# A change to a kernel

A Trainium2 kernel in raw Bass. Each change is traced through the code before it is run; then its result is given, and at the end why.

## The inputs

From the reference program:

~~~python
kernel_name = 'mk_recurrent_d2_jaxref_r8_4bae57'
~~~

The reference program's inputs, by name, type and shape:

~~~text
L0_attn_x: float32 [16, 512, 128]
L0_attn_Wq: float32 [128, 1024]
L0_attn_Wkv: float32 [128, 64]
L0_attn_null_kv: float32 [64]
L0_attn_Wout: float32 [1024, 128]
L0_ffn_w_gate: int32 [384, 128]
L0_ffn_w_up: int32 [384, 128]
L0_ffn_w_down: int32 [128, 384]
L1_attn_W_qkv: float32 [128, 384]
L1_attn_b_qkv: float32 [384]
L1_attn_W_proj: float32 [128, 128]
L1_attn_b_proj: float32 [128]
L1_ffn_Win: float32 [128, 64]
L1_ffn_bin_: float32 [64]
L1_ffn_W1: float32 [64, 16]
L1_ffn_b1: float32 [64, 16]
L1_ffn_W2: float32 [64, 16]
L1_ffn_b2: float32 [64]
L1_ffn_Wout: float32 [64, 128]
L1_ffn_bout: float32 [128]
~~~

## The kernel

This version passes the check below. Parts that the changes do not touch are left out, as marked.

~~~python
from contextlib import ExitStack
import numpy as np
import concourse.bass as bass
from concourse import mybir
F32 = mybir.dt.float32
F32R = mybir.dt.float32r
BF16 = mybir.dt.bfloat16
I32 = mybir.dt.int32
ALU = mybir.AluOpType
ACT = mybir.ActivationFunctionType
P = 128
B, T, D = 16, 512, 128
NB = T // P
H = 16
NG = 4
GH = H // NG
D0 = 64
D1 = D // H
HID = 384
NHID = HID // P
M1, IN1 = 64, 16
NE = M1 * IN1 // P
EPS = 1e-5
CHAIN = (10, 15)
RING = 8
NEG = -1e30
DEQ = 1.0 / 127.0
RES = {}
_at = 0
for _name, _n in [("ident", P), ("wkv", P), ("vs", P), ("maskq", T), ("maskk", P), ("onehot", NG * 32), ("lowmask", 2),
                  ("bqk", 2 * NG), ("bqk_low", 2 * NG), ("wv", P), ("bv", P), ("wp", P), ("bp", P), ("win", P),
                  ("bin", 1), ("w1", NE), ("b1", NE), ("w2", NE * 32), ("b2", 1), ("wo1", P), ("bout", P)]:
    RES[_name] = (_at, _at + _n)
    _at += _n
NRES = _at
STG = {"wq": (0, 1024), "qk": (1024, 2048), "sel": (2048, 3072), "exp": (3072, 4096)}
NSTG = 4096
ST2 = {"nullsel": (0, 1024), "null": (1024, 1088)}
NST2 = 1088
KOFF = (0, 512, 896, 1152)
SPANS = [(slice(P * kb, P * kb + P), slice(P * kb, T), slice(*o)) for kb, o in enumerate(((0, 512), (0, 384), (0, 256), (256, 512)))]
def kw(kb):
    return T - P * kb
ROOM = {"ln0": 2, "nx0": 1, "xt0": 2, "kv": 1, "vs": 1, "prep0": 2, "sm0": 0.42, "st0": 0.6, "gate": 1, "up": 1,
        "down": 3, "max0": 0.7, "mt0": 0.5, "av0": 1.2, "den": 0.88, "denc": 1, "lt": 3, "rt": 2.8, "norm": 2,
        "out0": 1, "ln1": 1.5, "nx1": 3, "xt1": 3, "prep1": 3, "v1": 2.4, "s1": 2, "ex": 1, "con": 1, "ffo": 2,
        "sm1": 2, "st1": 2, "max1": 0.6, "mt1": 1, "av1": 1, "tr": 1, "att": 2, "proj": 2}
UNTIL = 0.97
def room(stp):
    return ROOM[stp[0]] if stp[0] in ROOM else ROOM[f"{stp[0]}{stp[1]}"]
def width(stp):
    return (1, GH)[stp[1]] if stp[0] in ("st", "sm") else 0
def units(layer, *heads):
    return [(kind, layer, h, u) for u in range(3) for kind, h in heads]
def spread_over(a, b, until):
    at = []
    for which, steps, end in ((0, a, 1), (1, b, until)):
        t, total = 0, sum(room(stp) for stp in steps)
        for stp in steps:
            at.append((t / total * end, which, len(at), stp))
            t += room(stp)
    return [stp for *_, stp in sorted(at)]
def first_half():
    s = [("ln", 0), ("nx", 0), ("xt", 0), ("kv",), ("prep0", 0), ("prep0", 1), ("vs",), ("gate", 0), ("up", 0)]
    s += units(0, ("sm", 0))
    s += units(0, ("sm", 1)) + [("gate", 1), ("up", 1)] + units(0, ("sm", 2)) + [("gate", 2)] + units(0, ("sm", 3))
    s += [("max", 0, 0), ("up", 2), ("prep0", 2), ("mt", 0, 0), ("down",)]
    for g in range(NG):
        h, p, more = GH * g, GH * g // 2, g + 1 < NG
        a = units(0, ("st", h), ("st", h + 1)) + [("av0", p, 0), ("av0", p, 1)] + units(0, ("st", h + 2), ("st", h + 3))
        if more:
            b = [("prep0", p + 3)] + units(0, ("sm", h + 4)) + units(0, ("sm", h + 5))
            a = spread_over(a, b + units(0, ("sm", h + 6)) + units(0, ("sm", h + 7)), 1) + [("max", 0, g + 1)]
        s += a + [("av0", p + 1, 0), ("av0", p + 1, 1)]
        if more:
            s += [("mt", 0, g + 1)]
        if g + 2 < NG:
            s += [("prep0", p + 4)]
        s += [("den", g)]
    return s + [("denc",)]
def second_half():
    s = [("lt",), ("rt",), ("norm", 0)]
    for p in range(1, H // 2):
        s += [("norm", p), ("out0", p - 1)]
    s += [("out0", H // 2 - 1), ("ln", 1), ("nx", 1), ("xt", 1)]
    s += [("prep1", 0), ("v1",), ("s1",), ("ex", 0), ("ex", 1), ("sm", 1, 0, 0)]
    s += [("ex", 2), ("ex", 3), ("sm", 1, 0, 1), ("con", 0), ("ex", 4), ("ex", 5)]
    s += [("sm", 1, 0, 2), ("ex", 6), ("ex", 7)]
    s += [("max", 1, 0), ("con", 1), ("mt", 1, 0), ("prep1", 1), ("ffo",)]
    for g in range(NG):
        n, more = g + 1, g + 1 < NG
        if more:
            s += [("st", 1, g, 0), ("sm", 1, n, 0), ("sm", 1, n, 1), ("st", 1, g, 1), ("sm", 1, n, 2)]
            s += [("max", 1, n), ("st", 1, g, 2), ("mt", 1, n)]
        else:
            s += [("st", 1, g, 0), ("st", 1, g, 1), ("st", 1, g, 2)]
        if g + 2 < NG:
# ... lines 98 to 100 left out
def merged(first, second):
    order = spread_over(first, second, UNTIL)
    kept = []
    while order:
        stp = order.pop(0)
        kept.append(stp)
        if stp[0] in ("av0", "av1") and stp[2] == 0:
# ... lines 108 to 115 left out
    order = kept
    for one, other in ((("lt",), ("gate", 0)), (("out0", H // 2 - 1), ("down",)), (("out0", H // 2 - 1), ("den", 0)),
                       (("down",), ("ex", 0)), (("vs",), ("xt", 1)), (("xt", 0), ("nx", 1)), (("nx", 0), ("ln", 1)),
                       (("lt",), ("max", 0, 0)), (("proj",), ("denc",))):
        assert order.index(one) < order.index(other), (one, other)
    return order
SUMS = 7
def bank_plan(steps):
    uses, order = [0] * 8, {}
    turn = 0
    def take(name, bank=None):
        nonlocal turn
        if bank is None:
            bank, turn = turn % 7, turn + 1
        order[name] = (bank, uses[bank])
        uses[bank] += 1
    for st in steps:
        kind = st[0]
        if kind in ("st", "sm") and st[1] == 1:
            for j in range(GH):
                take(st + (j,))
        elif kind in ("st", "sm"):
            take(st)
        elif kind == "prep1":
            take(("prep1", "q", st[1]))
            take(("prep1", "k", st[1]))
        elif kind in ("den", "out0"):
            if st[1] == 0:
                take((kind,), SUMS)
        elif kind in ("av0", "av1"):
            if st[2] == 0:
                take(st[:2])
        elif kind not in ("ln", "nx", "max", "denc"):
            take(st)
    return order, uses
class Trip:
    def __init__(self, steps, full, banks, bank_filled, bank_drained):
        self.steps = steps
        self.unit, self.uses = bank_plan(steps)
        self.full, self.banks, self.bank_filled, self.bank_drained = full, banks, bank_filled, bank_drained
        self.missing = [0] * 8
    def _before(self, i, b):
        return 0 if isinstance(i, int) and i == 0 else i * self.full[b] - self.missing[b]
    def _plan(self, name):
        return self.unit[name[0] if isinstance(name[0], tuple) else name]
    def has(self, *name):
        return name in self.unit
    def bank(self, *name):
        return self.banks[self._plan(name)[0]]
    def filled(self, *name):
        return self.bank_filled[self._plan(name)[0]]
    def drained(self, *name):
        return self.bank_drained[self._plan(name)[0]]
    def nth(self, i, *name):
        b, k = self._plan(name)
        return self._before(i, b) + (k + 1)
    def after(self, i, *name):
        b, k = self._plan(name)
        return self._before(i, b) + (k + 2)
    def distinct(self, own, *names):
        last = {}
        for name in names:
            b, k = self.unit[name]
            if b != (self.unit[own][0] if own else None) and k >= self.unit[last.get(b, name)][1]:
                last[b] = name
        return last.values()
    def earlier(self, i, b):
        return self._before(i, b) + 1
def two_layers(nc, x_d, res_d, stg_d, st2_d, wout_d, wg_d, wu_d, wd_d, out_d):
    with ExitStack() as ctx:
        def sb(name, shape, dt=F32):
            return ctx.enter_context(nc.sbuf_tensor(name, shape, dt))
        def sem(name):
            return ctx.enter_context(nc.semaphore(name))
# ... lines 190 to 206 left out
        k_lead, k_rest = sb("k_lead", [P, T], F32R), sb("k_rest", [P, 2, T], F32R)
        v0, s_null = sb("v0", [P, NB, D0]), sb("s_null", [P, H, NB])
        q_rest, cut1 = sb("q_rest", [P, 2, T], F32R), sb("cut1", [P, T], F32R)
        q_two, q_max = sb("q_two", [P, RING, T], F32R), sb("q_max", [P, RING, T], F32R)
# ... lines 211 to 228 left out
        banks = [ctx.enter_context(nc.psum_tensor(f"bank{n}", [P, T], F32)) for n in range(8)]
# ... lines 230 to 232 left out
        def R(name):
            return res[:, RES[name][0]:RES[name][1]]
        ident = R("ident")
        counts = {}
        def counting(name, per, half=0, step=1, base=0):
            s = sem(name)
            counts[s.name] = per, half, step, base
            return s
        def count(i, s, n):
            per, half, step, base = counts[s.name]
            return i * (per * step) + (n + base - half * per) * step
# ... lines 244 to 251 left out
        lead_made = counting("lead0_made", 2 + H // 2), counting("lead1_made", 2 + 2 * NG, 1)
        parts_made = counting("parts0_made", NG), counting("parts1_made", NG, 1)
        q_top = [counting(f"q_top{n}", 5 * H // 8, 0, 16) for n in range(4)]
        q_rows = counting("q_rows", H, 0, 16)
# ... lines 256 to 261 left out
        passed = sem("passed")
# ... lines 263 to 268 left out
        for trip in trips:
            trip.missing = [n - k for n, k in zip(full, trips[0].uses)]
        lead_of = {}
# ... lines 272 to 278 left out
        def _(sp):
# ... lines 280 to 290 left out
            def trip_sp(i, trip):
                bank, filled, drained, nth, after, earlier = trip.bank, trip.filled, trip.drained, trip.nth, trip.after, trip.earlier
                for stp in trip.steps:
# ... lines 294 to 298 left out
                    elif kind == "lt":
                        sp.wait_ge(out_stored, count(i, out_stored, 0))
                        sp.sem_inc(passed, 1)
                        sp.dma_start(x1_t[:], xv[i - 1]).then_inc(x_reloaded, 16)
                    elif kind == "prep0":
                        p = stp[1]
                        r, made = 2 * p % RING, q_top[p % 4]
                        rest = q_rest[:, p % 2, :].bitcast(F32)
                        up, low = slice(0, D0), slice(D0, P)
                        sp.wait_ge(lead_made[0], count(i, lead_made[0], lead_of[stp]))
                        sp.sem_inc(passed, 1)
                        sp.dma_start(q_two[up, r, :].bitcast(F32), q_max[up, r, :].bitcast(F32)).then_inc(made, 16)
                        sp.dma_start(q_two[low, r + 1, :].bitcast(F32), q_max[low, r, :].bitcast(F32)).then_inc(made, 16)
                        sp.wait_ge(drained(stp), after(i, stp))
                        sp.sem_inc(passed, 1)
                        sp.dma_start(q_two[low, r, :].bitcast(F32), rest[up]).then_inc(made, 16)
                        sp.dma_start(q_two[up, r + 1, :].bitcast(F32), rest[low]).then_inc(made, 16)
                        sp.dma_start(q_max[low, r + 1, :].bitcast(F32), q_max[low, r, :].bitcast(F32)).then_inc(made, 16)
                    elif kind == "mt":
                        layer, g = stp[1:]
                        src = max_t[layer][:, g % 2, :].bitcast(F32)
                        sp.wait_ge(drained(stp), after(i, stp))
                        sp.sem_inc(passed, 1)
                        if layer == 0:
                            for j in range(GH):
                                r, top = (GH * g + j) % RING, (0 if j % 2 else D0)
                                sp.dma_start(q_max[top:top + 2, r, :].bitcast(F32), src[8 * j:8 * j + 8]).then_inc(q_rows, 16)
                        else:
                            for j in range(GH):
                                sp.dma_start(q1_st[32 * j + 24:32 * j + 26, g % 2, :].bitcast(F32),
                                             src[8 * j:8 * j + 8]).then_inc(q1_rows, 16)
                    elif kind == "proj":
                        sp.wait_ge(out_made, count(i, out_made, 1))
                        sp.sem_inc(passed, 1)
                        sp.dma_start(ov[i - 1], x1_t[:]).then_inc(out_stored, 16)
            trip_sp(0, trips[0])
            with sp.Fori(1, B) as i:
                trip_sp(i, trips[1])
            trip_sp(B, trips[2])
            sp.wait_ge(out_stored, 16 * (B + 1))
            sp.wait_ge(x_loaded, 16 * (B + 1))
        @block.gpsimd
        def _(pool):
            ones = v1[:, :, 0:H * (D1 + 1)].rearrange("p n (h c) -> p n h c", h=H)[:, :, :, D1]
            for b in range(8):
                pool.sem_inc(bank_drained[b], 1)
            pool.sem_inc(out_stored, 16)
            nc.gpsimd.memset(half_neg[:], -0.5).then_inc(setup_g, 1)
            nc.gpsimd.memset(q_max[:].bitcast(F32), 0.0).then_inc(setup_g, 1)
            nc.gpsimd.memset(k_rest[:].bitcast(F32), 0.0).then_inc(setup_g, 1)
            nc.gpsimd.memset(rt_in[:], 0.0).then_inc(setup_g, 1)
            nc.gpsimd.memset(v1[:], 0.0).then_inc(setup_g, 1)
            pool.wait_ge(setup_g, 5)
            nc.gpsimd.memset(k_rest[D0:D0 + 2, 0, :].bitcast(F32), -1.0).then_inc(setup_g, 1)
            pool.wait_ge(setup_g, 6)
            nc.gpsimd.memset(k_rest[0:2, 1, :].bitcast(F32), -1.0).then_inc(setup_g, 1)
# ... lines 355 to 357 left out
            def rstd_of(i, layer):
                pool.wait_ge(var_made[layer], count(i, var_made[layer], 1))
                nc.gpsimd.tensor_tensor(rstd[:], var_e[:], half_neg[:], ALU.pow).then_inc(rstd_made[layer], 1)
# ... lines 361 to 367 left out
        def _(act):
            def copy(out, in_):
                return nc.scalar.activation(out, in_, ACT.Copy)
# ... lines 371 to 373 left out
            def trip_act(i, trip):
                bank, filled, drained, nth, after, earlier = trip.bank, trip.filled, trip.drained, trip.nth, trip.after, trip.earlier
                for stp in trip.steps:
                    kind = stp[0]
                    if kind == "xt":
                        act.wait_ge(filled(stp), nth(i, stp))
                        ps = bank(stp)
                        copy(xf[:], ps[:])
                        copy(x_lead[stp[1]][:], ps[:]).then_inc(lead_made[stp[1]], 1)
                    elif kind == "kv":
                        act.wait_ge(filled(stp), nth(i, stp))
                        ps = bank(stp)
                        copy(k_lead[:], ps[:]).then_inc(lead_made[0], 1)
                    elif kind == "prep0":
                        act.wait_ge(filled(stp), nth(i, stp))
                        ps = bank(stp)
                        copy(q_max[:, 2 * stp[1] % RING, :], ps[:]).then_inc(lead_made[0], 1)
                    elif kind == "prep1":
                        g = stp[1]
                        for n, which in enumerate("qk"):
                            act.wait_ge(filled("prep1", which, g), nth(i, "prep1", which, g))
                            ps = bank("prep1", which, g)
                            if n == 1:
                                act.wait_ge(drained("prep1", "q", g), after(i, "prep1", "q", g))
                            elif g >= 1:
                                act.wait_ge(drained("prep1", "k", g - 1), after(i, "prep1", "k", g - 1))
                            nc.scalar.activation(cut1[:], ps[:], ACT.Identity,
                                                 scale=R("lowmask")[:, n:n + 1],
                                                 bias=R("bqk_low")[:, NG * n + g:NG * n + g + 1]).then_inc(lead_made[1], 1)
                    elif kind == "mt":
                        layer, g = stp[1:]
# ... lines 405 to 407 left out
                        if layer == 0:
# ... lines 409 to 411 left out
                            nc.scalar.activation(p_null[:, GH * g:GH * g + GH, :], p_arg[:, GH * g:GH * g + GH, :],
                                                                  ACT.Exp, scale=D0 ** -0.5).then_inc(p_null_made, 1)
                    elif kind == "st" and stp[1] == 0:
                        h, u = stp[2:]
# ... lines 416 to 420 left out
                        nc.scalar.activation(probs[0][:, h % GH, a:b], ps[:, 0:b - a], ACT.Exp,
                                             scale=float(D0) ** -0.5).then_inc(drained(stp), 1)
                    elif kind == "st":
                        g, u = stp[2:]
                        if u == 0 and g >= 1:
                            act.wait_ge(filled("av1", g - 1), nth(i, "av1", g - 1))
                        a, b = ((0, 512), (512, 896), (896, 1280))[u]
                        for j in range(GH):
# ... lines 429 to 433 left out
                    elif kind == "gate":
                        act.wait_ge(filled(stp), nth(i, stp))
                        ps = bank(stp)
                        if stp[1] >= 1:
                            act.wait_ge(drained("gate", stp[1] - 1), after(i, "gate", stp[1] - 1))
                        nc.scalar.activation(th[:], ps[:], ACT.Tanh, scale=0.5).then_inc(th_made[0], 1)
                    elif kind == "down":
# ... lines 441 to 443 left out
                    elif kind == "av0" and stp[2] == 1:
                        p = stp[1]
                        act.wait_ge(filled("av0", p), nth(i, "av0", p))
                        copy(o0[:, p, :], bank("av0", p)[:]).then_inc(drained("av0", p), 1)
                    elif kind == "denc":
                        if trip.has("proj"):
# ... lines 450 to 458 left out
                    elif kind == "s1":
                        act.wait_ge(filled(stp), nth(i, stp))
                        ps = bank(stp)
                        act.wait_ge(drained("prep1", "k", 0), after(i, "prep1", "k", 0))
                        nc.scalar.activation(s_parts, ps[:], ACT.Identity, bias=R("bin")).then_inc(lead_made[1], 1)
                    elif kind == "ex":
                        n = stp[1]
# ... lines 466 to 477 left out
                    elif kind == "av1" and stp[2] == 1:
                        g = stp[1]
                        act.wait_ge(filled("av1", g), nth(i, "av1", g))
                        copy(o1[:, g, :], bank("av1", g)[:]).then_inc(drained("av1", g), 1)
                    elif kind == "att":
                        act.wait_ge(filled(stp), nth(i, stp))
# ... lines 484 to 490 left out
        def _(dve):
# ... lines 492 to 494 left out
            def setup(ins):
                nonlocal n
                n += 1
                ins.then_inc(setup_b, 1)
                dve.wait_ge(setup_b, n)
            def stg(name):
                return stage[:, STG[name][0]:STG[name][1]]
            def cut_weights(lead, rest, full):
                setup(v.tensor_copy(lead, full))
                setup(v.tensor_tensor(rest, full, lead.bitcast(F32), ALU.subtract))
# ... lines 505 to 513 left out
                setup(v.tensor_reduce(R("vs")[:, D0 + h:D0 + h + 1], gated0[:, 0:D0], mybir.AxisListType.X, ALU.add))
# ... lines 515 to 523 left out
            def trip_dve(i, trip):
                bank, filled, drained, nth, after, earlier = trip.bank, trip.filled, trip.drained, trip.nth, trip.after, trip.earlier
                chained = [iter(range(1, n + 1)) for n in CHAIN]
                for stp in trip.steps:
# ... lines 528 to 551 left out
                    elif kind == "xt":
                        dve.wait_ge(lead_made[stp[1]], count(i, lead_made[stp[1]], lead_of[stp]))
                        ps = bank(stp)
                        v.tensor_tensor(x_rest[stp[1]][:], ps[:], x_lead[stp[1]][:].bitcast(F32),
                                        ALU.subtract).then_inc(drained(stp), 1)
                    elif kind == "kv":
                        dve.wait_ge(lead_made[0], count(i, lead_made[0], lead_of[stp]))
                        ps = bank(stp)
                        v.tensor_tensor(k_rest[0:D0, 0, :], ps[0:D0, :], k_lead[0:D0, :].bitcast(F32), ALU.subtract)
                        v.tensor_tensor(k_rest[D0:P, 1, :], ps[D0:P, :], k_lead[D0:P, :].bitcast(F32),
                                        ALU.subtract).then_inc(drained(stp), 1)
                    elif kind == "vs":
                        dve.wait_ge(filled(stp), nth(i, stp))
                        ps = bank(stp)[:].rearrange("p (n c) -> p n c", n=NB)
                        v.tensor_copy(v0[:], ps[:, :, 0:D0])
                        v.tensor_copy(s_null[:].rearrange("p h n -> p n h"), ps[:, :, D0:D0 + H]).then_inc(drained(stp), 1)
                    elif kind == "prep0":
                        p = stp[1]
                        dve.wait_ge(lead_made[0], count(i, lead_made[0], lead_of[stp]))
                        if p >= 2:
                            dve.wait_ge(q_top[p % 4 - 2], count(i, q_top[p % 4 - 2], 5 * ((p - 2) // 4 + 1)))
                        v.tensor_tensor(q_rest[:, p % 2, :], bank(stp)[:], q_max[:, 2 * p % RING, :].bitcast(F32),
                                        ALU.subtract).then_inc(drained(stp), 1)
                    elif kind == "prep1":
                        g = stp[1]
                        if g >= 2:
                            dve.wait_ge(drained("st", 1, g - 2, 2, GH - 1), after(i, "st", 1, g - 2, 2, GH - 1))
                        for n, (which, dst) in enumerate((("q", q1_st[:, g % 2, :]), ("k", k1_st[:, g % 2, :]))):
                            dve.wait_ge(lead_made[1], count(i, lead_made[1], lead_of[stp] - 1 + n))
                            v.scalar_tensor_tensor(dst, bank("prep1", which, g)[:], R("bqk")[:, NG * n + g:NG * n + g + 1],
                                                   cut1[:].bitcast(F32), ALU.add, ALU.subtract).then_inc(drained("prep1", which, g), 1)
                    elif kind == "sm":
                        layer, n, u = stp[1:]
                        for name, h in [(stp, n)] if layer == 0 else [(stp + (j,), GH * n + j) for j in range(GH)]:
                            dve.wait_ge(filled(name), nth(i, name))
                            ps = bank(name)
                            dve.sem_inc(passed, 1)
                            for qb in ((3,), (2, 0), (1,))[u]:
                                w, at = P * (qb + 1), (P if qb == 2 else 0)
                                last = v.tensor_tensor_reduce(ps[:, at:at + w], ps[:, at:at + w], R("maskq")[:, T - w:T], 1.0, -3e38,
                                                              ALU.add, ALU.max, rowmax[layer][:, h % GH, qb:qb + 1])
                            last.then_inc(drained(name), 1)
                    elif kind == "max":
                        layer, g = stp[1:]
                        name = ("sm", 0, GH * g + 3, 2) if layer == 0 else ("sm", 1, g, 2, GH - 1)
                        dve.wait_ge(drained(*name), after(i, *name))
                        if layer == 0:
                            sn = s_null[:, GH * g:GH * g + GH, :]
                            v.tensor_tensor(rowmax[layer][:], rowmax[layer][:], sn, ALU.max).then_inc(dve_chain[layer], 1)
                            dve.wait_ge(dve_chain[layer], count(i, dve_chain[layer], next(chained[layer])))
                            v.tensor_tensor(p_arg[:, GH * g:GH * g + GH, :], sn, rowmax[layer][:],
                                            ALU.subtract).then_inc(p_arg_made, 1)
                        mp = max_parts[layer][:, g % 2, :].rearrange("p (h c n) -> p h c n", c=2, h=GH)
                        lead, rest = mp[:, :, 0], mp[:, :, 1]
                        v.tensor_copy(lead.bitcast(F32R), rowmax[layer][:]).then_inc(dve_chain[layer], 1)
                        dve.wait_ge(dve_chain[layer], count(i, dve_chain[layer], next(chained[layer])))
                        v.tensor_tensor(rest, rowmax[layer][:], lead, ALU.subtract).then_inc(parts_made[layer], 1)
                    elif kind == "gate":
                        dve.wait_ge(th_made[0], count(i, th_made[0], stp[1] + 1))
                        if stp[1] >= 1:
                            dve.wait_ge(drained("up", stp[1] - 1), after(i, "up", stp[1] - 1))
                        ps = bank(stp)
                        v.scalar_tensor_tensor(hg[:], th[:], 1.0, ps[:], ALU.add, ALU.mult).then_inc(drained(stp), 1)
                    elif kind == "up":
                        dve.wait_ge(filled(stp), nth(i, stp))
                        ps = bank(stp)
                        dve.wait_ge(drained("gate", stp[1]), after(i, "gate", stp[1]))
                        v.tensor_tensor(hidden[:, stp[1], :], ps[:], hg[:], ALU.mult).then_inc(drained(stp), 1)
                    elif kind == "down":
# ... lines 621 to 664 left out
                    elif kind == "s1":
                        dve.wait_ge(lead_made[1], count(i, lead_made[1], lead_of[stp]))
                        ps = bank(stp)
                        v.scalar_tensor_tensor(s_parts[M1:P, :], ps[M1:P, :], R("bin")[M1:P], s_parts[M1:P, :].bitcast(F32),
# ... lines 669 to 710 left out
        def _(pe):
# ... lines 712 to 718 left out
            def trip_pe(i, trip):
                bank, filled, drained, nth, after, earlier = trip.bank, trip.filled, trip.drained, trip.nth, trip.after, trip.earlier
                def three(ps, w_lead, w_rest, x_l, x_r):
                    mm(ps, w_lead, x_l, start=True, stop=False)
                    mm(ps, w_rest, x_l, start=False, stop=False)
                    return mm(ps, w_lead, x_r, start=False, stop=True)
                def masked(ps, u):
                    if u < 2:
                        mm(ps[:, 0:P], maskk_b[:], ident_b[:], start=True, stop=False, skip_group_check=True)
                    else:
                        both_diag = ps[:].rearrange("p (n c) -> p n c", n=2)[:, :, 0:P]
                        mm(both_diag, maskk_b[:], ident_b[:].unsqueeze(1).broadcast_to([P, 2, P]), start=True, stop=False,
                           skip_group_check=True)
                def queries(q, qs):
                    return q[:, qs] if qs.stop - qs.start > P else q[:, qs].unsqueeze(1).broadcast_to([q.shape[0], 2, P])
                for stp in trip.steps:
# ... lines 735 to 742 left out
                    elif kind == "kv":
# ... lines 744 to 746 left out
                        ps = bank(stp)
                        mm(ps[:], R("wkv"), xf[:], start=True, stop=True).then_inc(filled(stp), 1)
                    elif kind == "vs":
                        pe.wait_ge(drained(stp), nth(i, stp))
                        ps = bank(stp)
                        for n in range(NB):
                            last = mm(ps[:, P * n:P * n + P], xf[:, P * n:P * n + P], R("vs"), start=True, stop=True)
                        last.then_inc(filled(stp), 1)
                    elif kind == "prep0":
                        h = stp[1]
                        pe.wait_ge(drained(stp), nth(i, stp))
                        three(bank(stp)[:], wq_lead[:, h], wq_rest[:, h], x_lead[0][:], x_rest[0][:]).then_inc(filled(stp), 1)
                    elif kind == "prep1":
                        g = stp[1]
                        if g == 0:
                            for name in trip.distinct(("prep1", "q", g), ("xt", 1)):
                                pe.wait_ge(drained(name), after(i, name))
                        for n, which in enumerate("qk"):
                            name = ("prep1", which, g)
                            pe.wait_ge(drained(name), nth(i, name))
                            three(bank(name)[:], qk_lead[:, n, g], qk_rest[:, n, g], x_lead[1][:],
                                  x_rest[1][:]).then_inc(filled(name), 1)
                    elif kind == "sm" and stp[1] == 0:
                        h, u = stp[2:]
                        if h == 0 and u == 0:
                            pe.wait_ge(drained("kv"), after(i, "kv"))
                        if h % 2 == 0 and u == 0:
                            p = h // 2
                            pe.wait_ge(q_top[p % 4], count(i, q_top[p % 4], 5 * (p // 4 + 1)))
                        pe.wait_ge(drained(stp), nth(i, stp))
                        ps = bank(stp)
                        for qb in ((3,), (0, 2), (1,))[u]:
                            w, at = P * max(qb + 1, 2), (P if qb == 2 else 0)
                            last = mm(ps[:, at:at + w], q_two[:, h % RING, P * qb:P * qb + P], k_lead[:, 0:w], start=True, stop=True)
                        last.then_inc(filled(stp), 1)
                    elif kind == "sm":
                        g, u = stp[2:]
                        pe.wait_ge(drained("prep1", "k", g), after(i, "prep1", "k", g))
                        for m, qb in enumerate(((3,), (0, 2), (1,))[u]):
                            w, at = P * max(qb + 1, 2), (P if qb == 2 else 0)
                            for j in range(GH):
                                name = stp + (j,)
                                if m == 0:
                                    pe.wait_ge(drained(name), nth(i, name))
                                rows = slice(32 * j, 32 * j + 32)
                                last = mm(bank(name)[:, at:at + w], q1_st[rows, g % 2, P * qb:P * qb + P], k1_st[rows, g % 2, 0:w],
                                          start=True, stop=True)
                                if qb in (3, 2, 1):
                                    last.then_inc(filled(name), 1)
                    elif kind == "mt":
                        layer, g = stp[1:]
                        pe.wait_ge(parts_made[layer], count(i, parts_made[layer], g + 1))
                        pe.wait_ge(drained(stp), nth(i, stp))
                        ps = bank(stp)
                        nc.tensor.transpose(ps[0:2 * GH * NB, 0:P], max_parts[layer][:, g % 2, :], ident).then_inc(filled(stp), 1)
                    elif kind == "st" and stp[1] == 0:
                        h, u = stp[2:]
                        if h % GH == 0 and u == 0:
                            pe.wait_ge(q_rows, count(i, q_rows, GH * (h // GH + 1)))
                        pe.wait_ge(drained(stp), nth(i, stp))
                        ps = bank(stp)
                        masked(ps, u)
                        for kb in ((0,), (1,), (2, 3))[u]:
                            ks, qs, o = SPANS[kb]
                            mm(ps[:, o], k_lead[:, ks], queries(q_two[:, h % RING], qs), start=False, stop=False, skip_group_check=True)
                            last = mm(ps[:, o], k_rest[:, h % 2, ks], queries(q_max[:, h % RING], qs), start=False, stop=True,
                                      skip_group_check=True)
                        last.then_inc(filled(stp), 1)
                    elif kind == "st":
                        g, u = stp[2:]
                        if u == 0:
                            pe.wait_ge(q1_rows, count(i, q1_rows, GH * (g + 1)))
                        for j in range(GH):
# ... lines 820 to 822 left out
                        for kb in ((0,), (1,), (2, 3))[u]:
                            ks, qs, o = SPANS[kb]
                            for j in range(GH):
                                rows = slice(32 * j, 32 * j + 32)
                                last = mm(bank(stp + (j,))[:, o], k1_st[rows, g % 2, ks], queries(q1_st[rows, g % 2], qs),
                                          start=False, stop=True, skip_group_check=True)
                                if kb != 2:
                                    last.then_inc(filled(stp + (j,)), 1)
                    elif kind == "gate" or kind == "up":
                        n = 0 if kind == "gate" else 1
                        pe.wait_ge(drained(stp), nth(i, stp))
                        three(bank(stp)[:], wgu_lead[:, n, stp[1]], wgu_rest[:, n, stp[1]], x_lead[0][:],
                              x_rest[0][:]).then_inc(filled(stp), 1)
                    elif kind == "down":
                        for name in trip.distinct(stp, ("up", NHID - 1)):
                            pe.wait_ge(drained(name), after(i, name))
                        pe.wait_ge(drained(stp), nth(i, stp))
                        ps = bank(stp)
                        for n in range(NB):
                            for c in range(NHID):
                                last = mm(ps[:, P * n:P * n + P], hidden[:, c, P * n:P * n + P], wdown[:, c], start=c == 0,
                                          stop=c == NHID - 1)
                        last.then_inc(filled(stp), 1)
                    elif kind == "av0":
                        p, part = stp[1:]
                        if p == 0 and part == 0:
                            for name in trip.distinct(("av0", p), ("vs",)):
                                pe.wait_ge(drained(name), after(i, name))
                        if part == 0:
                            pe.wait_ge(drained("st", 0, 2 * p + 1, 2), after(i, "st", 0, 2 * p + 1, 2))
                            pe.wait_ge(drained("av0", p), nth(i, "av0", p))
                        ps = bank("av0", p)
                        for kb in ((0, 3), (1, 2))[part]:
                            for c in range(2):
                                pr = probs[0][:, (2 * p + c) % GH, KOFF[kb]:KOFF[kb] + kw(kb)]
                                last = mm(ps[D0 * c:D0 * c + D0, P * kb:T], v0[:, kb, :], pr, start=kb == 0, stop=kb == 2,
                                          skip_group_check=True)
                        if part == 1:
                            last.then_inc(filled("av0", p), 1)
                    elif kind == "den":
                        g = stp[1]
                        if g == 0:
                            pe.wait_ge(drained("den"), nth(i, "den"))
                        ps = bank("den")
                        for kb in range(NB):
                            for j in range(GH):
                                pr = probs[0][:, j, KOFF[kb]:KOFF[kb] + kw(kb)]
                                last = mm(ps[32 * j:32 * j + 32, P * kb:T], R("onehot")[:, 32 * g:32 * g + 32], pr,
                                          start=kb == 0 and g == 0, stop=kb == NB - 1 and g == NG - 1, skip_group_check=True)
                        last.then_inc(probs_used, 1)
                        if g == NG - 1:
# ... lines 874 to 889 left out
                    elif kind == "norm":
# ... lines 891 to 893 left out
                        pe.wait_ge(drained(stp), nth(i, stp))
                        mm(bank(stp)[:], sel[:, stp[1]], rt_r[:], start=True, stop=True).then_inc(filled(stp), 1)
                    elif kind == "out0":
                        p = stp[1]
# ... lines 898 to 914 left out
                    elif kind == "s1":
                        pe.wait_ge(drained(stp), nth(i, stp))
                        mm(bank(stp)[:], R("win"), xf[:], start=True, stop=True).then_inc(filled(stp), 1)
                    elif kind == "ex":
                        if stp[1] == 0:
                            for name in trip.distinct(stp, ("s1",)):
                                pe.wait_ge(drained(name), after(i, name))
                        pe.wait_ge(drained(stp), nth(i, stp))
                        mm(bank(stp)[:], spread[:, stp[1]], s_parts, start=True, stop=True).then_inc(filled(stp), 1)
                    elif kind == "con":
                        half = stp[1]
                        pe.wait_ge(drained(stp), nth(i, stp))
                        for name in trip.distinct(stp, ("ex", 4 * half + 2), ("ex", 4 * half + 3)):
                            pe.wait_ge(drained(name), after(i, name))
                        for n in range(4 * half, 4 * half + 4):
                            j = n % 4
                            last = mm(bank(stp)[32 * j:32 * j + 32, :], R("w2")[:, 32 * n:32 * n + 32], pieces[:, j, :],
                                      start=True, stop=True, skip_group_check=True)
                        last.then_inc(filled(stp), 1)
                    elif kind == "ffo":
                        for name in trip.distinct(stp, ("con", 1)):
                            pe.wait_ge(drained(name), after(i, name))
                        pe.wait_ge(drained(stp), nth(i, stp))
                        ps = bank(stp)
                        for n in range(NB):
                            last = mm(ps[:, P * n:P * n + P], g1[:, P * n:P * n + P], R("wo1"), start=True, stop=True)
                        last.then_inc(filled(stp), 1)
                    elif kind == "av1":
                        g, part = stp[1:]
                        if g == 0 and part == 0:
                            for name in trip.distinct(("av1", g), ("v1",)):
                                pe.wait_ge(drained(name), after(i, name))
                        if part == 0:
                            pe.wait_ge(drained("st", 1, g, 2, GH - 1), after(i, "st", 1, g, 2, GH - 1))
                            pe.wait_ge(drained("av1", g), nth(i, "av1", g))
                        ps = bank("av1", g)
                        for kb in ((0, 3), (1, 2))[part]:
                            for j in range(GH):
                                at = (D1 + 1) * (GH * g + j)
                                pr = probs[1][:, j, KOFF[kb]:KOFF[kb] + kw(kb)]
                                last = mm(ps[32 * j:32 * j + 32, P * kb:T], v1[:, kb, at:at + 32], pr, start=kb == 0,
                                          stop=kb == 2, skip_group_check=True)
                        if part == 1:
                            last.then_inc(filled("av1", g), 1)
                    elif kind == "tr":
                        n = stp[1]
                        if n == 0:
                            for name in trip.distinct(stp, ("av1", NG - 1)):
                                pe.wait_ge(drained(name), after(i, name))
                        pe.wait_ge(drained(stp), nth(i, stp))
# ... lines 965 to 988 left out
def kernel(L0_attn_x, L0_attn_Wq, L0_attn_Wkv, L0_attn_null_kv, L0_attn_Wout, L0_ffn_w_gate, L0_ffn_w_up, L0_ffn_w_down,
# ... lines 990 to 995 left out
    rows = lambda v: np.broadcast_to(a(v).reshape(1, -1), (P, a(v).size))
# ... lines 997 to 1015 left out
    vs = np.zeros((P, P), f)
# ... lines 1017 to 1041 left out
    two = lambda v: np.concatenate([v, v], axis=1)
# ... lines 1043 to 1061 left out
    aps = [nc.dram_tensor(f"{n}_dram", v.shape, mybir.dt.from_np(v.dtype), kind="ExternalInput").ap() for n, v in arrays.items()]
    out = nc.dram_tensor("out", (B, T, D), F32, kind="ExternalOutput").ap()
# ... lines 1064 to 1067 left out
~~~

## The check

Each version is built for the chip and then run in the instruction-level simulator with its race detector on. The run must end, and the outputs must be finite and agree with the reference within bounds. A version can fail by a data race, a semaphore race, a deadlock, NaN or inf, wrong values, a read of memory that it has not written, or a refusal by the build. The simulator fills memory that was never written with NaN and refuses most reads of bytes that still belong to an earlier tile.

## Change 1, to the kernel above

~~~diff
--- before.py
+++ after.py
@@ -41,7 +41,7 @@
 SPANS = [(slice(P * kb, P * kb + P), slice(P * kb, T), slice(*o)) for kb, o in enumerate(((0, 512), (0, 384), (0, 256), (256, 512)))]
 def kw(kb):
     return T - P * kb
-ROOM = {"ln0": 2, "nx0": 1, "xt0": 2, "kv": 1, "vs": 1, "prep0": 2, "sm0": 0.42, "st0": 0.6, "gate": 1, "up": 1,
+ROOM = {"ln0": 2, "nx0": 1, "xt0": 2, "kv": 1, "vs": 1, "prep0": 2, "sm0": 0.84, "st0": 0.6, "gate": 1, "up": 1,
         "down": 3, "max0": 0.7, "mt0": 0.5, "av0": 1.2, "den": 0.88, "denc": 1, "lt": 3, "rt": 2.8, "norm": 2,
         "out0": 1, "ln1": 1.5, "nx1": 3, "xt1": 3, "prep1": 3, "v1": 2.4, "s1": 2, "ex": 1, "con": 1, "ffo": 2,
         "sm1": 2, "st1": 2, "max1": 0.6, "mt1": 1, "av1": 1, "tr": 1, "att": 2, "proj": 2}
@@ -49,7 +49,9 @@
 def room(stp):
     return ROOM[stp[0]] if stp[0] in ROOM else ROOM[f"{stp[0]}{stp[1]}"]
 def width(stp):
-    return (1, GH)[stp[1]] if stp[0] in ("st", "sm") else 0
+    if stp[0] not in ("st", "sm"):
+        return 0
+    return GH if stp[1] == 1 else 2 if stp[0] == "sm" else 1
 def units(layer, *heads):
     return [(kind, layer, h, u) for u in range(3) for kind, h in heads]
 def spread_over(a, b, until):
@@ -62,15 +64,14 @@
     return [stp for *_, stp in sorted(at)]
 def first_half():
     s = [("ln", 0), ("nx", 0), ("xt", 0), ("kv",), ("prep0", 0), ("prep0", 1), ("vs",), ("gate", 0), ("up", 0)]
-    s += units(0, ("sm", 0))
-    s += units(0, ("sm", 1)) + [("gate", 1), ("up", 1)] + units(0, ("sm", 2)) + [("gate", 2)] + units(0, ("sm", 3))
+    s += units(0, ("sm", 0)) + [("gate", 1), ("up", 1)] + units(0, ("sm", 1))[:2] + [("gate", 2)] + units(0, ("sm", 1))[2:]
     s += [("max", 0, 0), ("up", 2), ("prep0", 2), ("mt", 0, 0), ("down",)]
     for g in range(NG):
         h, p, more = GH * g, GH * g // 2, g + 1 < NG
         a = units(0, ("st", h), ("st", h + 1)) + [("av0", p, 0), ("av0", p, 1)] + units(0, ("st", h + 2), ("st", h + 3))
         if more:
-            b = [("prep0", p + 3)] + units(0, ("sm", h + 4)) + units(0, ("sm", h + 5))
-            a = spread_over(a, b + units(0, ("sm", h + 6)) + units(0, ("sm", h + 7)), 1) + [("max", 0, g + 1)]
+            b = [("prep0", p + 3)] + units(0, ("sm", p + 2)) + units(0, ("sm", p + 3))
+            a = spread_over(a, b, 1) + [("max", 0, g + 1)]
         s += a + [("av0", p + 1, 0), ("av0", p + 1, 1)]
         if more:
             s += [("mt", 0, g + 1)]
@@ -134,7 +135,10 @@
         if kind in ("st", "sm") and st[1] == 1:
             for j in range(GH):
                 take(st + (j,))
-        elif kind in ("st", "sm"):
+        elif kind == "sm":
+            for c in range(2):
+                take(st + (c,))
+        elif kind == "st":
             take(st)
         elif kind == "prep1":
             take(("prep1", "q", st[1]))
@@ -320,6 +324,9 @@
                         sp.wait_ge(drained(stp), after(i, stp))
                         sp.sem_inc(passed, 1)
                         if layer == 0:
+                            for p in (2 * g, 2 * g + 1):
+                                sp.wait_ge(q_top[p % 4], count(i, q_top[p % 4], 5 * (p // 4 + 1)))
+                                sp.sem_inc(passed, 1)
                             for j in range(GH):
                                 r, top = (GH * g + j) % RING, (0 if j % 2 else D0)
                                 sp.dma_start(q_max[top:top + 2, r, :].bitcast(F32), src[8 * j:8 * j + 8]).then_inc(q_rows, 16)
@@ -582,7 +589,7 @@
                                                    cut1[:].bitcast(F32), ALU.add, ALU.subtract).then_inc(drained("prep1", which, g), 1)
                     elif kind == "sm":
                         layer, n, u = stp[1:]
-                        for name, h in [(stp, n)] if layer == 0 else [(stp + (j,), GH * n + j) for j in range(GH)]:
+                        for name, h in [(stp + (c,), (2, GH)[layer] * n + c) for c in range((2, GH)[layer])]:
                             dve.wait_ge(filled(name), nth(i, name))
                             ps = bank(name)
                             dve.sem_inc(passed, 1)
@@ -593,7 +600,7 @@
                             last.then_inc(drained(name), 1)
                     elif kind == "max":
                         layer, g = stp[1:]
-                        name = ("sm", 0, GH * g + 3, 2) if layer == 0 else ("sm", 1, g, 2, GH - 1)
+                        name = ("sm", 0, 2 * g + 1, 2, 1) if layer == 0 else ("sm", 1, g, 2, GH - 1)
                         dve.wait_ge(drained(*name), after(i, *name))
                         if layer == 0:
                             sn = s_null[:, GH * g:GH * g + GH, :]
@@ -767,21 +774,27 @@
                             three(bank(name)[:], qk_lead[:, n, g], qk_rest[:, n, g], x_lead[1][:],
                                   x_rest[1][:]).then_inc(filled(name), 1)
                     elif kind == "sm" and stp[1] == 0:
-                        h, u = stp[2:]
-                        if h == 0 and u == 0:
-                            pe.wait_ge(drained("kv"), after(i, "kv"))
-                        if h % 2 == 0 and u == 0:
-                            p = h // 2
-                            pe.wait_ge(q_top[p % 4], count(i, q_top[p % 4], 5 * (p // 4 + 1)))
-                        pe.wait_ge(drained(stp), nth(i, stp))
-                        ps = bank(stp)
-                        for qb in ((3,), (0, 2), (1,))[u]:
+                        p, u = stp[2:]
+                        if p == 0 and u == 0:
+                            for name in trip.distinct(stp + (0,), ("kv",)):
+                                pe.wait_ge(drained(name), after(i, name))
+                        if u == 0:
+                            pe.wait_ge(lead_made[0], count(i, lead_made[0], lead_of[("prep0", p)]))
+                        for m, qb in enumerate(((3,), (0, 2), (1,))[u]):
                             w, at = P * max(qb + 1, 2), (P if qb == 2 else 0)
-                            last = mm(ps[:, at:at + w], q_two[:, h % RING, P * qb:P * qb + P], k_lead[:, 0:w], start=True, stop=True)
-                        last.then_inc(filled(stp), 1)
+                            for c in range(2):
+                                name = stp + (c,)
+                                if m == 0:
+                                    pe.wait_ge(drained(name), nth(i, name))
+                                rows = slice(D0 * c, D0 * c + D0)
+                                last = mm(bank(name)[:, at:at + w], q_max[rows, 2 * p % RING, P * qb:P * qb + P], k_lead[rows, 0:w],
+                                          start=True, stop=True)
+                                if qb > 0:
+                                    last.then_inc(filled(name), 1)
                     elif kind == "sm":
                         g, u = stp[2:]
-                        pe.wait_ge(drained("prep1", "k", g), after(i, "prep1", "k", g))
+                        for name in trip.distinct(stp + (0,), ("prep1", "k", g)):
+                            pe.wait_ge(drained(name), after(i, name))
                         for m, qb in enumerate(((3,), (0, 2), (1,))[u]):
                             w, at = P * max(qb + 1, 2), (P if qb == 2 else 0)
                             for j in range(GH):
@@ -801,6 +814,8 @@
                         nc.tensor.transpose(ps[0:2 * GH * NB, 0:P], max_parts[layer][:, g % 2, :], ident).then_inc(filled(stp), 1)
                     elif kind == "st" and stp[1] == 0:
                         h, u = stp[2:]
+                        if h % 2 == 0 and u == 0:
+                            pe.wait_ge(q_top[h // 2 % 4], count(i, q_top[h // 2 % 4], 5 * (h // 8 + 1)))
                         if h % GH == 0 and u == 0:
                             pe.wait_ge(q_rows, count(i, q_rows, GH * (h // GH + 1)))
                         pe.wait_ge(drained(stp), nth(i, stp))
@@ -849,7 +864,8 @@
                             for name in trip.distinct(("av0", p), ("vs",)):
                                 pe.wait_ge(drained(name), after(i, name))
                         if part == 0:
-                            pe.wait_ge(drained("st", 0, 2 * p + 1, 2), after(i, "st", 0, 2 * p + 1, 2))
+                            for name in trip.distinct(("av0", p), ("st", 0, 2 * p + 1, 2)):
+                                pe.wait_ge(drained(name), after(i, name))
                             pe.wait_ge(drained("av0", p), nth(i, "av0", p))
                         ps = bank("av0", p)
                         for kb in ((0, 3), (1, 2))[part]:
@@ -945,7 +961,8 @@
                             for name in trip.distinct(("av1", g), ("v1",)):
                                 pe.wait_ge(drained(name), after(i, name))
                         if part == 0:
-                            pe.wait_ge(drained("st", 1, g, 2, GH - 1), after(i, "st", 1, g, 2, GH - 1))
+                            for name in trip.distinct(("av1", g), ("st", 1, g, 2, GH - 1)):
+                                pe.wait_ge(drained(name), after(i, name))
                             pe.wait_ge(drained("av1", g), nth(i, "av1", g))
                         ps = bank("av1", g)
                         for kb in ((0, 3), (1, 2))[part]:
~~~

### Trace

1. The diff, in order.
 - `ROOM["sm0"]` goes from 0.42 to 0.84. `width` gives 2 for `sm` of layer 0.
 - `first_half` makes one `sm` unit per head pair p, not per head.
 - `bank_plan` takes two PSUM banks per unit, `stp + (c,)`.
 - SP `mt`, layer 0: two waits on `q_top` before the row DMAs into `q_max`.
 - DVE `sm` loops over two names, and `max` waits on `("sm", 0, 2 * g + 1, 2, 1)`.
 - PE `sm` of layer 0 reads `q_max[rows, 2p % RING]` and `k_lead[rows]` with 64-row operands. It waits on `lead_made[0]`, and its `q_top` wait goes.
 - PE `st` of layer 0 gains the `q_top` wait.
 - Layer-1 `sm`, `av0` and `av1` wrap their waits in `distinct`.

2. Schedule. There were 48 units of 0.42 and there are now 24 of 0.84, both 20.16. The first stretch was 12 x 0.42 = 5.04 and is 6 x 0.84 = 5.04, so `max 0 0` and `down` keep their positions in `spread_over`. Everything up to `gate 0` is untouched. Could an assert in `merged` now fail? Its named steps of the first half (`gate 0`, `down`, `den 0`, `max 0 0`, `vs`, `xt 0`, `nx 0`, `denc`) start at unchanged sums, so the printed part leaves them alone. Later groups: b was 2 + 12 x 0.42 = 7.04 and is 2 + 6 x 0.84 = 7.04.

3. Pair order. Before g=0: prep0 0, 1, then sm 0, 1, then prep0 2. g=0 (p=0): prep0 3, sm 2, sm 3, then prep0 4 at the end. g=1 (p=2): prep0 5, sm 4, sm 5, then prep0 6. g=2 (p=4): prep0 7, sm 6, sm 7. Every pair is prepared before its `sm`.

4. Names and indices. DVE: `(2, GH)[layer] * n + c` gives h = 2p+c for layer 0 and 4n+c for layer 1; `h % GH` covers slots 0..3 over pairs 2g and 2g+1. The last unit of group g is pair 2g+1, u=2, c=1, exactly what `max` names. `drained(*name)` with five elements goes through `_plan` as a plain key. Layer 1 names are unchanged.

5. Increments. u=0: qb=3, one increment per name. u=1: qb 0 has none, qb 2 has one. u=2: qb 1 has one. So there is one `filled` per name, on its last matmul, and DVE gives one `drained`. For u=1, qb 0 writes columns 0:256 and qb 2 writes 128:512; columns 0:128 keep qb 0, and DVE reads 128:512 and 0:128. Both are written.

6. Operands. Does `q_max[:, 2p%8]` hold both heads? SP copies its up half to `q_two[up, r]` and its low half to `q_two[low, r+1]`, so rows 0:64 are head 2p and rows 64:128 head 2p+1. `k_rest` subtracts `k_lead` in both halves and the old sum paired lead and rest with them, so k stands in both. Start partitions are 0 and 64 for both operands, K=64, w at least 256, output within one 2 KiB bank.

7. Values. The old maximum used (lead + rest) of q against k lead; the new one uses lead alone. The same `rowmax` feeds `p_arg` and, via `max_parts`, the `-1.0` rows in `st`. A slightly different shift cancels in the softmax, so no error follows.

8. Row tiles. c=0 and c=1 sit in different row groups. The Trainium skill's PSUM page warns that two row tiles may not write one bank at once. `take` gives them `turn % 7` and the next turn, always two different banks. Reuse of a bank waits on `drained(name)` at m==0, after DVE has read it. Closed.

9. Does PE read `q_max` before ACT writes it? `lead_made[0]` at `lead_of[("prep0", p)]` is incremented by that very ACT copy. All ten increments a trip come from ACT, in one sequence. Its key is the same `stp` that SP and DVE already use.

10. The removed `q_top` wait did other work. First, `mt` writes `q_max[64:66, r]` for even heads while prep0 DMAs read `q_max[low, r]`. Now SP waits for `q_top[p % 4]` at 5*(p//4+1), times 16, for p = 2g and 2g+1. For g=0: `q_top[0]` and `q_top[1]` at 80. For g=3 (pairs 6, 7): `q_top[2]`, `q_top[3]` at 160. prep0 DMAs add five each, two pairs per semaphore, ten per trip. Both have been issued before that `mt`, so no cycle.

11. Second, `q_two` for `st`: the wait returns at even h. h=0 gives `q_top[0]` at 5, h=8 `q_top[0]` at 10, h=14 `q_top[3]` at 10. The odd head uses the same pair.

12. Third, ring reuse. prep0 4 rewrites `q_max` slot 0. PE issues it after st 0 and 1, which waited for `q_top[0]`; ACT waits for its `filled`. The tensor-engine page states that matmuls complete in program order. prep0 7 reuses pair 3, whose st 6, 7 belong to g=1, before g=2. The same chain keeps the increments for p+4 from meeting a wait for p.

13. Fourth, `q_rest` over the back edge. DVE has a wait only for p >= 2. Trip i+1, p=0 rewrites `q_rest[:, 0]`, read by pair 6's DMAs. PE waits for `q_top[2]` at 10 in st 12 and for `q_top[3]` at st 14, before next trip's prep0 0, and DVE follows through `lead_made`. Order kept.

14. `mt` rows against the new `sm` reads of `q_max[64:66]`: PE sm, filled, DVE drained, `max`, `parts_made`, transpose, drained, SP. All reads of the group precede the write.

15. `distinct`. It drops a wait only when both names share a bank. For kv at use k and own at k' > k, nth = k'+1 is at least k+2 = after(kv), and that own wait comes before the first matmul. The same arithmetic serves `prep1 k`, `st` against `av0` and `av1`. For `kv` on another bank the wait stays, so `k_rest` is finished before `st`.

16. Held banks. `av0` keeps its bank from part 0 to part 1; seven takes in between would wait for ever. `width` now reports 2 for `sm`, in step with `bank_plan`. The loop using it in `merged` is partly left out, as are parts of `second_half`, `trip_act` and `trip_sp`; nothing printed shows an overflow.

17. Weighing. Riskiest is PE reading `q_max` directly while DMAs and `mt` touch the same slot. It is closed by the `lead_made[0]` wait before, and for the later write by the SP `q_top` waits plus the max chain. The residual risk is a held bank in the unseen lines. The forecast is a pass.

Verdict before the run: it passes the check (chance of passing: 84 in 100).

### Result

The version passed the check. It also gave the right result on a Trainium2 chip.

## Why change 1 passed

A near version failed with a data race:

~~~text
RaceCondition: Single-core race (core 0)
WRITE(q_max) without proper synchronization with prior op READ(q_max) that updates q_top1 to 80, but this WRITE only waited on q_top1 >= 0. Both are SDMA packets (numbered per (queue, engine) ring, over the whole run, in the order their producers registered them): prior is packets on HWDGE queue of SP (qSPDynamicHW) engines 0,1,2,3,4,5,6,7,8,9,10,11,12,13,14,15 (#18 on engine 0); current is packets on HWDGE queue of SP (qSPDynamicHW) engines 0,1 (#26 on engine 0): the two DMAs spray these bytes over their engines differently (or the simulator does not know which engine moves which byte of one  [cut]
[cut]
~~~

From that version to this one (the hunks that bear on the fault; 4 others are left out):

~~~diff
--- before.py
+++ after.py
@@ -325,4 +325,7 @@
                         sp.sem_inc(passed, 1)
                         if layer == 0:
+                            for p in (2 * g, 2 * g + 1):
+                                sp.wait_ge(q_top[p % 4], count(i, q_top[p % 4], 5 * (p // 4 + 1)))
+                                sp.sem_inc(passed, 1)
                             for j in range(GH):
                                 r, top = (GH * g + j) % RING, (0 if j % 2 else D0)
~~~

The rule, from the code and the message, is that, where the two DMAs spray the shared bytes over their engines differently, the DMA writing a slot must be ordered after the DMAs that still read it have finished reading, here by its own queue's wait on their semaphore at its full count or through a chain of waits. The weak place is `mt` of layer 0. It writes `q_max[top:top + 2, r, :]`, and for even heads those are rows 64:66, which the `prep0` DMAs of that pair read as `q_max[low, r, :]`.

The old PE `sm` waited for `q_top` at u == 0, so the chain `filled`, `drained`, `max`, `parts_made`, transpose, `mt` carried that order to SP. For its queries the new `sm` waits only for `lead_made[0]`, the ACT copy, so the chain no longer covers the DMAs.

The near version lacked SP's two waits on `q_top[p % 4]`. Its message names a WRITE of `q_max` against a READ that brings `q_top1` to 80, five DMAs of 16, which is pair 1. The write is likely j = 2 of group 0, into slot 2. Pair 0 was still covered: DVE waits for `q_top[0]` in `prep0` 2, and SP waits for that step's `drained` before it reaches `mt`.

With the added loop, g = 0 waits for `q_top[0]` and `q_top[1]` at 80, and g = 3 for `q_top[2]` and `q_top[3]` at 160. All those DMAs are issued earlier on SP, so no cycle arises.

The trace in hindsight. The forecast was right. Step 10 decided it: it named the wait removed from PE `sm`, the overlap of `mt` with `q_max[low, r]`, and the SP waits at 80 and 160 that replace it; the near version's message shows that race. Steps 11 to 13 followed the other duties of the removed wait to their replacements, and step 15 closed the `distinct` hunks. Step 16 rested on left-out lines of `merged` for the banks held by `av0` and `av1`; the completed run settles that doubt for the simulator, and the right result on the chip agrees. The asserts of step 2 also held, since the build went through.

To carry over. When a compute step stops reading a DMA-made copy and its semaphore wait goes, list each later write of the DMAs' source that relied on that wait through a chain, and check that the writing queue now waits for those DMAs itself or through another chain that still holds.
